# A change to a kernel

A Trainium2 kernel in Tile for eight cores. Each change is traced through the code before it is run; then its result is given, and at the end why.

## The inputs

From the reference program:

~~~python
kernel_name = 'mk_conv_seq_d1_conv_nchw512_372756'
_drawn_inputs = setup_float32
def setup_float32(seed: int = 0):
    np.random.seed(seed)
    _w = jnp.asarray
    def _rec_inputs():
        import jax
        import jax.numpy as jnp
        _gk = jax.random.key(0)
        x = 7.22e-05 + 1 * jax.random.normal(jax.random.fold_in(_gk, 1), (16, 512, 32, 32), jnp.float32)
        return x
    x = _rec_inputs()
    def _L0_conv_setup():
        import jax, jax.numpy as jnp
        import numpy as np
        NUM_GROUPS = 32
        EPS = 1e-06
        NUM_HEADS = 8
        def group_norm32(x, gamma, beta):
            b, c, h, w = x.shape
            xf = x.astype(jnp.float32).reshape(b, NUM_GROUPS, -1)
            mean = xf.mean(axis=-1, keepdims=True)
            var = xf.var(axis=-1, keepdims=True)
            xn = ((xf - mean) * jax.lax.rsqrt(var + EPS)).reshape(b, c, h, w)
            xn = xn * gamma[None, :, None, None] + beta[None, :, None, None]
            return xn.astype(x.dtype)
        key = jax.random.key(0)
        ks = jax.random.split(key, 4)
        b, c, h, w = (16, 512, 32, 32)
        x = jax.random.normal(ks[0], (b, c, h, w), dtype=jnp.float32)
        w_qkv = jax.random.normal(ks[1], (3 * c, c), dtype=jnp.float32) * (1.0 / np.sqrt(c))
        b_qkv = jnp.zeros((3 * c,), dtype=jnp.float32)
        w_proj = jax.random.normal(ks[2], (c, c), dtype=jnp.float32) * (1.0 / np.sqrt(c))
        b_proj = jnp.zeros((c,), dtype=jnp.float32)
        gamma = jnp.ones((c,), dtype=jnp.float32)
        beta = jnp.zeros((c,), dtype=jnp.float32)
        return {'x': x, 'w_qkv': w_qkv, 'b_qkv': b_qkv, 'w_proj': w_proj, 'b_proj': b_proj, 'gamma': gamma, 'beta': beta}
    _L0_conv_all = _L0_conv_setup()
    _L0_conv_in = {k: v for k, v in _L0_conv_all.items() if k in ('w_qkv', 'b_qkv', 'w_proj', 'b_proj', 'gamma', 'beta', )}
    del _L0_conv_all
    return {
        "x": x,
        "L0_conv_w_qkv": _L0_conv_in["w_qkv"],
        "L0_conv_b_qkv": _L0_conv_in["b_qkv"],
        "L0_conv_w_proj": _L0_conv_in["w_proj"],
        "L0_conv_b_proj": _L0_conv_in["b_proj"],
        "L0_conv_gamma": _L0_conv_in["gamma"],
        "L0_conv_beta": _L0_conv_in["beta"],
    }
def setup_float32(seed=0):
    import zlib
    import numpy as np
    out = dict(_drawn_inputs(seed))
    spreads = {'L0_conv_b_qkv': (0.0, 0.1),
     'L0_conv_b_proj': (0.0, 0.1),
     'L0_conv_gamma': (1.0, 0.2),
     'L0_conv_beta': (0.0, 0.1)}
    factors = {}
    for name, (base, spread) in spreads.items():
        noise = np.random.default_rng([zlib.crc32(name.encode()), seed]).standard_normal(out[name].shape)
        drawn = base * np.exp(spread * noise) if base else spread * noise
        out[name] = jnp.asarray(drawn.astype(out[name].dtype))
    for name, factor in factors.items():
        out[name] = (out[name] * factor).astype(out[name].dtype)
    return out
def setup_inputs():
    return {k: jnp.asarray(v).astype(jnp.bfloat16) for k, v in setup_float32(0).items()}
~~~

## The kernel

This version passes the check below.

~~~python
import concourse.bass as bass
import concourse.tile as tile
from concourse import mybir
from concourse.masks import make_identity
from concourse.libnrt import PhysicalAddress
from concourse.kernels.custom_comms.operand import get_peer_info
BF = mybir.dt.bfloat16
F32 = mybir.dt.float32
ACT = mybir.ActivationFunctionType
OP = mybir.AluOpType
ET = mybir.EngineType
L2P = {PhysicalAddress.from_phys(p).to_logical(): PhysicalAddress.from_phys(p) for p in range(128)}
NB = 2
NT = 4
HW = 1024
SCALE = 0.125
EPS = 1e-6
SLICES = {0: [(0, 512), (512, 512)], 1: [(0, 512), (512, 256), (768, 256)]}
def input_shard_spec():
    return {"x": (("core_a", "core_b", "hbm"), None, None, None)}
class Step:
    __slots__ = ("b", "si", "n0", "ns", "pair", "ms", "unit")
class Unit:
    __slots__ = ("b", "si", "n0", "ns", "pair", "steps", "idx", "ptiles")
def build_units():
    units = []
    for b in range(NB):
        combos = []
        for si, (n0, ns) in enumerate(SLICES[b]):
            for pair in range(4):
                combos.append((si, n0, ns, pair))
        for si, n0, ns, pair in combos:
            u = Unit()
            u.b, u.si, u.n0, u.ns, u.pair, u.idx = b, si, n0, ns, pair, len(units)
            u.steps = []
            u.ptiles = {}
            units.append(u)
    steps = []
    for u in units:
        per = 512 // u.ns
        for m0 in range(0, 8, per):
            s = Step()
            s.b, s.si, s.n0, s.ns, s.pair, s.unit = u.b, u.si, u.n0, u.ns, u.pair, u
            s.ms = list(range(m0, m0 + per))
            u.steps.append(len(steps))
            steps.append(s)
    return units, steps
def kernel(tc, ins, outs):
    nc = tc.nc
    out = outs[0]
    x, wqkv, bqkv = ins["x"], ins["L0_conv_w_qkv"], ins["L0_conv_b_qkv"]
    wproj, bproj = ins["L0_conv_w_proj"], ins["L0_conv_b_proj"]
    gamma, beta = ins["L0_conv_gamma"], ins["L0_conv_beta"]
    units, steps = build_units()
    pieces = [(b, si, n0, ns) for b in range(NB) for si, (n0, ns) in enumerate(SLICES[b])]
    land = {}
    for b, si, n0, ns in pieces:
        land[b, si] = nc.dram_tensor(f"land_{b}_{si}", [8, 128, NT * ns], BF)
    from contextlib import ExitStack
    with ExitStack() as st:
        def pool(name, bufs=1, **kw):
            return st.enter_context(tc.tile_pool(name=name, bufs=bufs, **kw))
        const = pool("const")
        psS = pool("psS", 2, space=bass.MemoryType.PSUM)
        psM = pool("psM", 4, space=bass.MemoryType.PSUM)
        ppool = pool("ppool", 34)
        work = pool("work", 2)
        opool = pool("opool", 3)
        xs = [const.tile([128, NT, HW], BF, name=f"x{b}") for b in range(NB)]
        xn = [const.tile([128, NT, HW], BF, name=f"xn{b}") for b in range(NB)]
        wT = const.tile([128, NT, 1536], BF, name="wT")
        wpT = const.tile([128, NT, 512], BF, name="wpT")
        qk = [[const.tile([128, 2, HW], BF, name=f"qk{b}_{p}") for p in range(4)] for b in range(NB)]
        vv = [[const.tile([128, 8, 65], BF, name=f"v{b}_{m}") for m in range(8)] for b in range(NB)]
        ident = const.tile([128, 128], BF, name="ident")
        gmat = const.tile([128, 128], F32, name="gmat")
        par = const.tile([24, 128], BF, name="par")
        parT = const.tile([128, 24], F32, name="parT")
        bvb = const.tile([128, 512], BF, name="bvb")
        rzall = const.tile([128, 128], F32, name="rzall")
        def xsrc(b, t):
            return x[b, t * 128:(t + 1) * 128].rearrange("p h w -> p (h w)")
        for t in range(NT):
            nc.sync.dma_start(out=xs[0][:, t], in_=xsrc(0, t))
        nc.gpsimd.dma_start(out=par[0:4], in_=gamma.rearrange("(t p) -> t p", p=128))
        nc.gpsimd.dma_start(out=par[4:8], in_=beta.rearrange("(t p) -> t p", p=128))
        nc.gpsimd.dma_start(out=par[8:12], in_=bproj.rearrange("(t p) -> t p", p=128))
        nc.gpsimd.dma_start(out=par[12:24], in_=bqkv.rearrange("(t p) -> t p", p=128))
        for k in range(NT):
            nc.sync.dma_start(out=wT[:, k, 0:1024], in_=wqkv[0:1024, k * 128:(k + 1) * 128], transpose=True)
        for k in range(NT):
            nc.sync.dma_start(out=wT[:, k, 1024:1536], in_=wqkv[1024:1536, k * 128:(k + 1) * 128], transpose=True)
        for k in range(NT):
            nc.sync.dma_start(out=wpT[:, k, :], in_=wproj[:, k * 128:(k + 1) * 128], transpose=True)
        nc.sync.dma_start(out=bvb[:], in_=bqkv[1024:1536].rearrange("(a n) -> a n", a=1).to_broadcast([128, 512]))
        nc.sync.dma_start(out=xs[1][:], in_=x[1].rearrange("(t p) h w -> p t (h w)", p=128))
        st.enter_context(tc.manual_schedule(engines={ET.PE, ET.DVE, ET.Activation, ET.Pool}))
        make_identity(nc, ident[:])
        nc.gpsimd.memset(gmat[:], 1.0 / 16)
        nc.gpsimd.affine_select(out=gmat[:].rearrange("p (g j) -> p g j", j=16), in_=gmat[:].rearrange("p (g j) -> p g j", j=16),
                                pattern=[[-16, 8], [0, 16]], compare_op=OP.is_ge, fill=0.0, base=0, channel_multiplier=1)
        nc.gpsimd.affine_select(out=gmat[:].rearrange("p (g j) -> p g j", j=16), in_=gmat[:].rearrange("p (g j) -> p g j", j=16),
                                pattern=[[16, 8], [0, 16]], compare_op=OP.is_ge, fill=0.0, base=15, channel_multiplier=-1)
        for b in range(NB):
            for m in range(8):
                nc.gpsimd.memset(vv[b][m][:, :, 64:65], 1.0)
        def mm_tile(shape, dtype, name):
            return psM.tile(shape, dtype, name=name, tag="mm")
        wm = const.tile([128, 512], BF, name="wm")
        nc.vector.memset(wm[:], 0.0)
        epst = const.tile([128, 1], F32, name="epst")
        nc.vector.memset(epst[:], EPS)
        sq = const.tile([128, 1], F32, name="sq")
        nc.scalar.activation(sq[:], epst[:], ACT.Sqrt)
        def warm(n):
            wps = mm_tile([128, 512], F32, "wps")
            for i in range(n):
                nc.tensor.matmul(wps[:], wm[:, 0:128], wm[:], start=True, stop=True)
        warm(24)
        ptp = mm_tile([128, 24], BF, "ptp")
        nc.tensor.transpose(ptp[:], par[:], ident[0:24, 0:24])
        gT, bT, bpT, bqT = parT[:, 0:4], parT[:, 4:8], parT[:, 8:12], parT[:, 12:24]
        st2s = [const.tile([128, NT + 1, 2], F32, name=f"st2_{b}") for b in range(NB)]
        abt = [const.tile([128, 2, NT], F32, name=f"ab{b}") for b in range(NB)]
        def stat_tiles(b, halves):
            bss = {}
            for t, hs in halves:
                bss[t] = work.tile([128, 2, 6], F32, name=f"bs{t}")
                for h in hs:
                    nc.vector.bn_stats(bss[t][:, h], xs[b][:, t, h * 512:(h + 1) * 512])
            for t, hs in halves:
                nc.vector.bn_aggr(st2s[b][:, t], bss[t][:, 0:len(hs)].rearrange("p a f -> p (a f)"))
            for t, hs in halves:
                mt = st2s[b][:, t, 0:1]
                nc.vector.scalar_tensor_tensor(st2s[b][:, t, 1:2], mt, mt, st2s[b][:, t, 1:2], op0=OP.mult, op1=OP.add)
                if len(hs) == 1:
                    nc.vector.tensor_scalar(st2s[b][:, t], st2s[b][:, t], 0.5, None, op0=OP.mult)
        def stat_act(b, t, col, lo):
            junk = work.tile([128, HW], BF, name="junk")
            src = xs[b][:, t, lo:HW]
            nc.scalar.activation(junk[:, lo:HW], src, ACT.Identity, scale=1.0 / HW, accum_out=st2s[b][:, col, 0:1])
            nc.scalar.activation(junk[:, lo:HW], src, ACT.Square, scale=1.0 / 32, accum_out=st2s[b][:, col, 1:2])
        def stat_fin(b):
            st2 = st2s[b]
            gp = mm_tile([128, NT, 2], F32, "gp")
            nc.tensor.matmul(gp[:].rearrange("p t k -> p (t k)"), gmat[:], st2[:, 0:NT].rearrange("p t k -> p (t k)"), start=True, stop=(b == 1))
            if b == 0:
                nc.tensor.matmul(gp[:, NT - 1], gmat[:], st2[:, NT], start=False, stop=True)
            gs = work.tile([128, NT, 2], F32, name="gs")
            nc.vector.tensor_copy(gs[:], gp[:])
            var = work.tile([128, NT], F32, name="var")
            nc.vector.tensor_tensor(var[:], gs[:, :, 0], gs[:, :, 0], op=OP.mult)
            nc.vector.tensor_tensor(var[:], gs[:, :, 1], var[:], op=OP.subtract)
            rstd = work.tile([128, NT], F32, name="rstd")
            if b == 0:
                nc.vector.tensor_scalar(var[:], var[:], 0.0, None, op0=OP.max)
                nc.scalar.activation(rstd[:], var[:], ACT.Sqrt, bias=epst[:])
                nc.vector.reciprocal(rstd[:], rstd[:])
            else:
                nc.vector.tensor_scalar(var[:], var[:], 0.0, EPS, op0=OP.max, op1=OP.add)
                ri = rstd[:].bitcast(mybir.dt.int32)
                nc.vector.tensor_scalar(ri, var[:].bitcast(mybir.dt.int32), 1, None, op0=OP.logical_shift_right)
                nc.vector.tensor_scalar(ri, ri, -1, 0x5F3759DF, op0=OP.mult, op1=OP.add)
                tmp = work.tile([128, NT], F32, name="tmp")
                for _ in range(3):
                    nc.gpsimd.tensor_tensor(tmp[:], rstd[:], rstd[:], op=OP.mult)
                    nc.gpsimd.tensor_tensor(tmp[:], tmp[:], var[:], op=OP.mult)
                    nc.gpsimd.tensor_scalar(tmp[:], tmp[:], -0.5, 1.5, op0=OP.mult, op1=OP.add)
                    nc.gpsimd.tensor_tensor(rstd[:], rstd[:], tmp[:], op=OP.mult)
            a, bb = abt[b][:, 0], abt[b][:, 1]
            eng = nc.vector if b == 0 else nc.gpsimd
            eng.tensor_tensor(a, rstd[:], gT, op=OP.mult)
            eng.tensor_tensor(bb, gs[:, :, 0], a, op=OP.mult)
            eng.tensor_tensor(bb, bT, bb, op=OP.subtract)
        def xnorm(b, t):
            a, bb = abt[b][:, 0], abt[b][:, 1]
            if b == 0 and t == 1:
                nc.scalar.activation(xn[b][:, t], xs[b][:, t], ACT.Identity, bias=bb[:, t:t + 1], scale=a[:, t:t + 1])
            elif b == 0:
                nc.vector.tensor_scalar(xn[b][:, t], xs[b][:, t], a[:, t:t + 1], bb[:, t:t + 1], op0=OP.mult, op1=OP.add)
            else:
                nc.gpsimd.tensor_scalar(xn[b][:, t], xs[b][:, t], a[:, t:t + 1], bb[:, t:t + 1], op0=OP.mult, op1=OP.add)
        stat_act(0, 1, 1, 0)
        stat_act(0, 3, 4, 512)
        stat_tiles(0, [(0, (0, 1)), (2, (0, 1)), (3, (0,))])
        nc.vector.tensor_copy(parT[:], ptp[:])
        stat_fin(0)
        warm(9)
        for t in (0, 2, 3, 1):
            xnorm(0, t)
        KORD = (0, 2, 3, 1)
        def f_qk(b, pair, which, half):
            def go():
                ps = mm_tile([128, 512], F32, "qkps")
                ot = which * 4 + pair
                for k in KORD:
                    nc.tensor.matmul(ps[:], wT[:, k, ot * 128:(ot + 1) * 128], xn[b][:, k, half * 512:(half + 1) * 512],
                                     start=(k == KORD[0]), stop=(k == KORD[-1]))
                nc.vector.tensor_scalar(qk[b][pair][:, which, half * 512:(half + 1) * 512], ps[:], bqT[:, ot:ot + 1], None, op0=OP.add)
            return go
        def f_v(b, m):
            def go():
                ps = mm_tile([128, 512], F32, "vps")
                for k in range(NT):
                    nc.tensor.matmul(ps[:], xn[b][:, k, m * 128:(m + 1) * 128], wT[:, k, 1024:1536],
                                     start=(k == 0), stop=(k == NT - 1))
                nc.vector.tensor_tensor(vv[b][m][:, :, 0:64], ps[:].rearrange("p (h d) -> p h d", d=64),
                                        bvb[:].rearrange("p (h d) -> p h d", d=64), op=OP.add)
            return go
        o_tiles = {}
        oT_tiles = {}
        avs = {}
        zoff = [0]
        def f_av(u, e, j):
            nt = u.ns // 128
            def go():
                if j == 0:
                    avs[u.idx, e] = mm_tile([128, 512], F32, "av")
                av = avs[u.idx, e]
                for m in range(8):
                    pt, off = u.ptiles[m]
                    nc.tensor.matmul(av[:, j * 65:(j + 1) * 65], pt[:, e, off + j * 128: off + (j + 1) * 128],
                                     vv[u.b][m][:, u.pair * 2 + e, :], start=(m == 0), stop=(m == 7))
                if j == nt - 1:
                    z0 = zoff[0]
                    zoff[0] += nt
                    if e == 0:
                        o_tiles[u.idx] = opool.tile([128, nt, 128], BF, name="o", tag="o")
                    rz = rzall[:, z0:z0 + nt].rearrange("p (n a) -> p n a", a=1)
                    avv = av[:, 0:nt * 65].rearrange("p (n d) -> p n d", d=65)
                    nc.vector.reciprocal(rz, avv[:, :, 64:65])
                    nc.vector.tensor_tensor(o_tiles[u.idx][:, :, e * 64:(e + 1) * 64], avv[:, :, 0:64],
                                            rz.to_broadcast([128, nt, 64]), op=OP.mult)
            return go
        def f_tr(u):
            nt = u.ns // 128
            def go():
                key = (u.b, u.si)
                if key not in oT_tiles:
                    oT_tiles[key] = opool.tile([128, 4, u.ns], BF, name=f"oT{u.ns}", tag="oT")
                tp = mm_tile([128, u.ns], BF, "trps")
                for j in range(nt):
                    nc.tensor.transpose(tp[:, j * 128:(j + 1) * 128], o_tiles[u.idx][:, j], ident[:])
                nc.vector.tensor_copy(oT_tiles[key][:, u.pair], tp[:])
            return go
        y_tiles = {}
        def f_proj(b, si, n0, ns, ct):
            def go():
                key = (b, si)
                if ct == 0:
                    y_tiles[key] = opool.tile([128, NT, ns], BF, name=f"y{ns}", tag="y")
                ps = mm_tile([128, ns], F32, "pjps")
                for k in range(NT):
                    nc.tensor.matmul(ps[:], wpT[:, k, ct * 128:(ct + 1) * 128], oT_tiles[key][:, k], start=(k == 0), stop=(k == NT - 1))
                nc.vector.scalar_tensor_tensor(y_tiles[key][:, ct], ps[:], bpT[:, ct:ct + 1], xs[b][:, ct, n0:n0 + ns], op0=OP.add, op1=OP.add)
                if ct == NT - 1:
                    send(b, si, n0, ns)
            return go
        piece_no = {(b, si): i for i, (b, si, _, _) in enumerate(pieces)}
        cc = st.enter_context(tc.collective(replica_groups=[list(range(8))], shared_outs=[l[:] for l in land.values()], sems=len(pieces)))
        first = [True]
        def send(b, si, n0, ns):
            recv = cc.sems[piece_no[b, si]]
            y = y_tiles[b, si]
            ld = land[b, si]
            for arm in tc.SwitchCoreId(engines=[ET.Pool, ET.SP], n=128):
                r = arm.logical % 8
                base = arm.logical - r
                if r != 0:
                    pi = get_peer_info(arm.pa, L2P[base])
                    cc.remote_dma(ld[r], y[:].rearrange("p t n -> p (t n)"), remote_sem=recv, pid=pi.peer_pid,
                                  routing_id=pi.peer_routing_id, dma_engine_mask=pi.peer_dma_mask)
                else:
                    if first[0]:
                        cc.wait_entry_barrier(synchronizes=[])
                    tot = sum(bin(get_peer_info(L2P[base + q], arm.pa).peer_dma_mask).count("1") for q in range(1, 8))
                    nc.sync.dma_start(out=out[b].rearrange("(t p) h w -> p t (h w)", p=128)[:, :, n0:n0 + ns], in_=y[:])
                    cc.wait_inc(recv, tot, acquire=[ld[:]])
                    for q in range(1, 8):
                        nc.sync.dma_start(out=out[q * 2 + b].rearrange("(t p) h w -> p t (h w)", p=128)[:, :, n0:n0 + ns],
                                          in_=ld[q].rearrange("p (t n) -> p t n", t=NT))
            first[0] = False
        MM = 0.263
        fill = []
        avq = []
        other = {}
        nsteps = len(steps)
        first_unit = {}
        for u in units:
            first_unit.setdefault((u.b, u.pair), u.steps[0])
        bstart = {0: 0, 1: min(u.steps[0] for u in units if u.b == 1)}
        vdone = [0, 0]
        def add(rel, dl, cost, fn, vb=None):
            fill.append([rel, dl, len(fill), cost, fn, vb])
        B1REL = 30
        half1 = {}
        for u in units:
            if u.n0 >= 512:
                half1.setdefault((u.b, u.pair), u.steps[0])
        for b in range(NB):
            for pair in range(4):
                st0 = first_unit[b, pair]
                for half in range(2):
                    for which in (1, 0):
                        if b == 0 and pair == 0 and half == 0:
                            continue
                        dl = half1[b, pair] - 3 if (half == 1 and which == 0) else st0 + 4 * half - 3
                        add(0 if b == 0 else B1REL, dl, 4 * MM, f_qk(b, pair, which, half))
            for m in range(8):
                add(0 if b == 0 else B1REL, bstart[b] + 10 + m, 4 * MM, f_v(b, m), b)
        lastu = {}
        for u in units:
            lastu[u.b, u.si] = u
            end = u.steps[-1] + 1
            nt = u.ns // 128
            n = len(u.steps)
            for e in range(2):
                for j in range(nt):
                    i = len(avq)
                    avq.append((end, i + (n + 2 if i >= 64 else max(16, min(24, 24 - (i - 16) * 8 // 24))), u, f_av(u, e, j), e == 1 and j == nt - 1))
        for t in range(NT):
            other.setdefault(12 + 3 * t, []).append(lambda t=t: stat_tiles(1, [(t, (0, 1))]))
        other.setdefault(24, []).append(lambda: stat_fin(1))
        for t in range(NT):
            other.setdefault(25, []).append(lambda t=t: xnorm(1, t))
        S = {}
        def emit_qk(s):
            stp = steps[s]
            t = psS.tile([128, 2, 512], F32, name="s", tag="s")
            S[s] = t
            for i, m in enumerate(stp.ms):
                for e in range(2):
                    q = qk[stp.b][stp.pair]
                    nc.tensor.matmul(t[:, e, i * stp.ns:(i + 1) * stp.ns], q[64 * e:64 * e + 64, 1, m * 128:(m + 1) * 128],
                                     q[64 * e:64 * e + 64, 0, stp.n0:stp.n0 + stp.ns], start=True, stop=True)
        def emit_exp(s):
            stp = steps[s]
            p = ppool.tile([128, 2, 512], BF, name="p", tag="p")
            nc.scalar.activation(p[:], S[s][:], ACT.Exp, scale=SCALE)
            for i, m in enumerate(stp.ms):
                stp.unit.ptiles[m] = (p, i * stp.ns)
        PAV, PQK, SW = 0.27, 0.27, 0.22
        future = {}
        for u in units:
            e = max(a[1] for a in avq if a[2] is u)
            future["tr", u.idx] = (e + 2, u.ns // 128 * 0.066)
            if lastu[u.b, u.si] is u:
                for ct in range(4):
                    future["pj", u.b, u.si, ct] = (e + 4 + ct * u.ns // 512, 4 * MM * u.ns / 512)
        def rate(s):
            items = [(a[1], PAV) for a in avq] + [(f[1], f[3]) for f in fill] + list(future.values())
            items.sort()
            best, w = 0.0, 0.0
            for d, c in items:
                w += c
                best = max(best, w / max(1, (min(d, nsteps) - s) // 2 + 1))
            return best
        later = []
        def emit_av(s):
            _, _, u, fn, last = avq.pop(0)
            later.append((1, fn))
            if last:
                d, c = future.pop(("tr", u.idx))
                add(s + 1, s + 2, c, f_tr(u))
                if lastu[u.b, u.si] is u:
                    for ct in range(4):
                        d, c = future.pop(("pj", u.b, u.si, ct))
                        add(s + 3, s + 4 + ct * u.ns // 512, c, f_proj(u.b, u.si, u.n0, u.ns, ct))
        for which in (1, 0):
            f_qk(0, 0, which, 0)()
        emit_qk(0)
        emit_qk(1)
        budget = 0.0
        for s in range(1, nsteps, 2):
            emit_exp(s - 1)
            emit_exp(s)
            budget = min(budget, 0.6) + rate(s)
            for q in (s - 1, s):
                for fn in other.pop(q, []):
                    fn()
            while True:
                cand = [f for f in fill if f[0] <= s]
                f = min(cand, key=lambda f: (f[1], f[2])) if cand else None
                a = avq[0] if avq and avq[0][0] <= s - 1 and vdone[avq[0][2].b] == 8 else None
                if f is not None and (f[1] <= s or (budget >= f[3] * 0.6 and not (a and a[1] <= f[1]))):
                    fill.remove(f)
                    if f[5] is not None:
                        vdone[f[5]] += 1
                    later.append((2 if f[3] < 0.4 else 0, f[4]))
                    budget -= f[3]
                elif a is not None and (a[1] <= s or budget >= PAV / 2):
                    emit_av(s)
                    budget -= PAV
                else:
                    break
            for _, fn in sorted(later, key=lambda it: it[0]):
                fn()
            later.clear()
            for q in (s + 1, s + 2):
                if q < nsteps:
                    emit_qk(q)
        while avq:
            emit_av(nsteps)
        for _, fn in later:
            fn()
        for f in sorted(fill, key=lambda f: (f[1], f[2])):
            f[4]()
~~~

## The check

Each version is built for the chip and then run in the instruction-level simulator with its race detector on. The run must end, and the outputs must be finite and agree with the reference within bounds. A version can fail by a data race, a semaphore race, a deadlock, NaN or inf, wrong values, a read of memory that it has not written, or a refusal by the build. The simulator fills memory that was never written with NaN and refuses most reads of bytes that still belong to an earlier tile. Tile gives a tile its slot at its first write; tiles of one tag take their slots in the order in which the code first writes them, while other ready work may be reordered; a deadlock over slots is found when the kernel is built. The race detector takes semaphore waits and drains, with what follows from them, as order. Queue order serves between TensorE's matmuls and transposes, except in the row-tile case below; on another engine it does not order a compute instruction's write after an earlier compute instruction's read, whatever the distance. It also counts as data races, when nothing orders them, two engines on one PSUM bank and 32-partition quadrant, reads included; two matmuls from different row tiles of one tiling mode into one bank and quadrant; and two Pool instructions in which different Q7 cores both read or both write the same 16 partitions, the cores being counted from each operand's start partition. A wait on an engine's compute instruction covers its earlier compute instructions. Most reads of SBUF or PSUM bytes last written under another tensor's name are refused, padding included.

## Change 1, to the kernel above

~~~diff
--- before.py
+++ after.py
@@ -198,39 +198,96 @@
                                      start=(k == KORD[0]), stop=(k == KORD[-1]))
                 nc.vector.tensor_scalar(qk[b][pair][:, which, half * 512:(half + 1) * 512], ps[:], bqT[:, ot:ot + 1], None, op0=OP.add)
             return go
-        def f_v(b, m):
-            def go():
-                ps = mm_tile([128, 512], F32, "vps")
-                for k in range(NT):
-                    nc.tensor.matmul(ps[:], xn[b][:, k, m * 128:(m + 1) * 128], wT[:, k, 1024:1536],
-                                     start=(k == 0), stop=(k == NT - 1))
+        sync = mybir.DependencyInfo(mybir.DependencyClass.Sync, mybir.DependencyReason.DATA)
+        fscr = const.tile([1, 1], F32, name="fscr")
+        def fence(mms):
+            f = nc.vector.memset(fscr[:], 0.0)
+            for m in mms:
+                tc.add_manual_dep(f.ins, m.ins.name, sync, reason="row tiles share a bank")
+            return f
+        def after(mm, f):
+            tc.add_manual_dep(mm.ins, f.ins.name, sync, reason="row tiles share a bank")
+        def f_pair(items, name):
+            state = {}
+            def go(ph):
+                if ph == 0:
+                    state["ps"] = [mm_tile([128, 512], F32, name) for _ in range(2)]
+                ps = state["ps"]
+                last = [None, None]
+                for ki in range(NT):
+                    for e in range(2):
+                        r = 64 * (e ^ ph)
+                        k, lhsT, rhs, ncol = items[e][0](ki)
+                        mm = nc.tensor.matmul(ps[e][:, 0:ncol], lhsT[r:r + 64], rhs[r:r + 64], start=(ph == 0 and ki == 0), stop=(ph == 1 and ki == NT - 1))
+                        last[e] = mm
+                        if ph == 1 and ki == 0:
+                            after(mm, state["fence"])
+                if ph == 0:
+                    state["fence"] = fence(last)
+                else:
+                    for e in range(2):
+                        items[e][1](ps[e])
+            return go
+        def i_qk(b, pair, which, half):
+            ot = which * 4 + pair
+            def mm(ki):
+                k = KORD[ki]
+                return k, wT[:, k, ot * 128:(ot + 1) * 128], xn[b][:, k, half * 512:(half + 1) * 512], 512
+            def ev(ps):
+                nc.vector.tensor_scalar(qk[b][pair][:, which, half * 512:(half + 1) * 512], ps[:], bqT[:, ot:ot + 1], None, op0=OP.add)
+            return mm, ev
+        def i_v(b, m):
+            def mm(k):
+                return k, xn[b][:, k, m * 128:(m + 1) * 128], wT[:, k, 1024:1536], 512
+            def ev(ps):
                 nc.vector.tensor_tensor(vv[b][m][:, :, 0:64], ps[:].rearrange("p (h d) -> p h d", d=64),
                                         bvb[:].rearrange("p (h d) -> p h d", d=64), op=OP.add)
-            return go
+            return mm, ev
         o_tiles = {}
         oT_tiles = {}
+        y_tiles = {}
+        zoff = [0]
+        def i_proj(b, si, n0, ns, ct):
+            key = (b, si)
+            def mm(k):
+                return k, wpT[:, k, ct * 128:(ct + 1) * 128], oT_tiles[key][:, k], ns
+            def ev(ps):
+                if ct == 0:
+                    y_tiles[key] = opool.tile([128, NT, ns], BF, name=f"y{ns}", tag="y")
+                nc.vector.scalar_tensor_tensor(y_tiles[key][:, ct], ps[:, 0:ns], bpT[:, ct:ct + 1], xs[b][:, ct, n0:n0 + ns], op0=OP.add, op1=OP.add)
+                if ct == NT - 1:
+                    send(b, si, n0, ns)
+            return mm, ev
         avs = {}
-        zoff = [0]
-        def f_av(u, e, j):
+        def f_av(u, ph, j):
             nt = u.ns // 128
             def go():
-                if j == 0:
-                    avs[u.idx, e] = mm_tile([128, 512], F32, "av")
-                av = avs[u.idx, e]
+                if ph == 0 and j == 0:
+                    avs[u.idx] = {"ps": [mm_tile([128, 512], F32, "av") for _ in range(2)]}
+                av = avs[u.idx]["ps"]
+                last = [None, None]
                 for m in range(8):
                     pt, off = u.ptiles[m]
-                    nc.tensor.matmul(av[:, j * 65:(j + 1) * 65], pt[:, e, off + j * 128: off + (j + 1) * 128],
-                                     vv[u.b][m][:, u.pair * 2 + e, :], start=(m == 0), stop=(m == 7))
-                if j == nt - 1:
+                    for e in range(2):
+                        r = 64 * (e ^ ph)
+                        mm = nc.tensor.matmul(av[e][:, j * 65:(j + 1) * 65], pt[r:r + 64, e, off + j * 128: off + (j + 1) * 128],
+                                              vv[u.b][m][r:r + 64, u.pair * 2 + e, :], start=(ph == 0 and m == 0 and j == 0),
+                                              stop=(ph == 1 and m == 7 and j == nt - 1))
+                        last[e] = mm
+                        if ph == 1 and m == 0 and j == 0:
+                            after(mm, avs[u.idx]["fence"])
+                if ph == 0 and j == nt - 1:
+                    avs[u.idx]["fence"] = fence(last)
+                if ph == 1 and j == nt - 1:
                     z0 = zoff[0]
-                    zoff[0] += nt
-                    if e == 0:
-                        o_tiles[u.idx] = opool.tile([128, nt, 128], BF, name="o", tag="o")
-                    rz = rzall[:, z0:z0 + nt].rearrange("p (n a) -> p n a", a=1)
-                    avv = av[:, 0:nt * 65].rearrange("p (n d) -> p n d", d=65)
-                    nc.vector.reciprocal(rz, avv[:, :, 64:65])
-                    nc.vector.tensor_tensor(o_tiles[u.idx][:, :, e * 64:(e + 1) * 64], avv[:, :, 0:64],
-                                            rz.to_broadcast([128, nt, 64]), op=OP.mult)
+                    zoff[0] += 2 * nt
+                    o_tiles[u.idx] = opool.tile([128, nt, 128], BF, name="o", tag="o")
+                    for e in range(2):
+                        rz = rzall[:, z0 + e * nt:z0 + (e + 1) * nt].rearrange("p (n a) -> p n a", a=1)
+                        avv = av[e][:, 0:nt * 65].rearrange("p (n d) -> p n d", d=65)
+                        nc.vector.reciprocal(rz, avv[:, :, 64:65])
+                        nc.vector.tensor_tensor(o_tiles[u.idx][:, :, e * 64:(e + 1) * 64], avv[:, :, 0:64],
+                                                rz.to_broadcast([128, nt, 64]), op=OP.mult)
             return go
         def f_tr(u):
             nt = u.ns // 128
@@ -238,23 +295,14 @@
                 key = (u.b, u.si)
                 if key not in oT_tiles:
                     oT_tiles[key] = opool.tile([128, 4, u.ns], BF, name=f"oT{u.ns}", tag="oT")
-                tp = mm_tile([128, u.ns], BF, "trps")
+                tp = [mm_tile([128, nt, 64], BF, "trps") for _ in range(2)]
                 for j in range(nt):
-                    nc.tensor.transpose(tp[:, j * 128:(j + 1) * 128], o_tiles[u.idx][:, j], ident[:])
-                nc.vector.tensor_copy(oT_tiles[key][:, u.pair], tp[:])
-            return go
-        y_tiles = {}
-        def f_proj(b, si, n0, ns, ct):
-            def go():
-                key = (b, si)
-                if ct == 0:
-                    y_tiles[key] = opool.tile([128, NT, ns], BF, name=f"y{ns}", tag="y")
-                ps = mm_tile([128, ns], F32, "pjps")
-                for k in range(NT):
-                    nc.tensor.matmul(ps[:], wpT[:, k, ct * 128:(ct + 1) * 128], oT_tiles[key][:, k], start=(k == 0), stop=(k == NT - 1))
-                nc.vector.scalar_tensor_tensor(y_tiles[key][:, ct], ps[:], bpT[:, ct:ct + 1], xs[b][:, ct, n0:n0 + ns], op0=OP.add, op1=OP.add)
-                if ct == NT - 1:
-                    send(b, si, n0, ns)
+                    for h in range(2):
+                        r = slice(64 * h, 64 * h + 64)
+                        nc.tensor.transpose(tp[h][:, j], o_tiles[u.idx][r, j], ident[r, r])
+                dst = oT_tiles[key][:, u.pair].rearrange("p (n h c) -> p n h c", h=2, c=64)
+                for h in range(2):
+                    nc.vector.tensor_copy(dst[:, :, h], tp[h][:])
             return go
         piece_no = {(b, si): i for i, (b, si, _, _) in enumerate(pieces)}
         cc = st.enter_context(tc.collective(replica_groups=[list(range(8))], shared_outs=[l[:] for l in land.values()], sems=len(pieces)))
@@ -298,26 +346,28 @@
             if u.n0 >= 512:
                 half1.setdefault((u.b, u.pair), u.steps[0])
         for b in range(NB):
+            need = {}
             for pair in range(4):
                 st0 = first_unit[b, pair]
-                for half in range(2):
-                    for which in (1, 0):
-                        if b == 0 and pair == 0 and half == 0:
-                            continue
-                        dl = half1[b, pair] - 3 if (half == 1 and which == 0) else st0 + 4 * half - 3
-                        add(0 if b == 0 else B1REL, dl, 4 * MM, f_qk(b, pair, which, half))
-            for m in range(8):
-                add(0 if b == 0 else B1REL, bstart[b] + 10 + m, 4 * MM, f_v(b, m), b)
+                need[pair, 1, 0] = need[pair, 0, 0] = st0
+                need[pair, 1, 1] = st0 + 4
+                need[pair, 0, 1] = half1[b, pair]
+            groups = [((0, 1, 0), (0, 0, 0)), ((0, 1, 1), (1, 1, 0)), ((1, 0, 0), (1, 1, 1)), ((2, 1, 0), (2, 0, 0)), ((2, 1, 1), (3, 1, 0)),
+                      ((3, 0, 0), (3, 1, 1)), ((0, 0, 1), (1, 0, 1)), ((2, 0, 1), (3, 0, 1))]
+            for g in groups[1 if b == 0 else 0:]:
+                add(0 if b == 0 else B1REL, min(need[k] for k in g) - 2, 4 * MM, f_pair([i_qk(b, *k) for k in g], "qkps"))
+            for m in range(0, 8, 2):
+                add(0 if b == 0 else B1REL, bstart[b] + 11 + m, 4 * MM, f_pair([i_v(b, m), i_v(b, m + 1)], "vps"), b)
         lastu = {}
         for u in units:
             lastu[u.b, u.si] = u
             end = u.steps[-1] + 1
             nt = u.ns // 128
             n = len(u.steps)
-            for e in range(2):
+            for ph in range(2):
                 for j in range(nt):
                     i = len(avq)
-                    avq.append((end, i + (n + 2 if i >= 64 else max(16, min(24, 24 - (i - 16) * 8 // 24))), u, f_av(u, e, j), e == 1 and j == nt - 1))
+                    avq.append((end, i + (n + 2 if i >= 64 else max(16, min(24, 24 - (i - 16) * 8 // 24))), u, f_av(u, ph, j), ph * nt + j))
         for t in range(NT):
             other.setdefault(12 + 3 * t, []).append(lambda t=t: stat_tiles(1, [(t, (0, 1))]))
         other.setdefault(24, []).append(lambda: stat_fin(1))
@@ -343,65 +393,95 @@
         future = {}
         for u in units:
             e = max(a[1] for a in avq if a[2] is u)
-            future["tr", u.idx] = (e + 2, u.ns // 128 * 0.066)
             if lastu[u.b, u.si] is u:
-                for ct in range(4):
-                    future["pj", u.b, u.si, ct] = (e + 4 + ct * u.ns // 512, 4 * MM * u.ns / 512)
+                for ct in range(0, 4, 2):
+                    future["pj", u.b, u.si, ct] = (e + 6 + ct * u.ns // 512, 4 * MM * u.ns / 512)
         def rate(s):
-            items = [(a[1], PAV) for a in avq] + [(f[1], f[3]) for f in fill] + list(future.values())
+            items = [(a[1], PAV) for a in avq] + list(future.values())
+            for f in fill:
+                items += [(f[1] - 2, f[3]), (f[1], f[3])]
+            items += [(s, o[3]) for o in opened]
             items.sort()
             best, w = 0.0, 0.0
             for d, c in items:
                 w += c
                 best = max(best, w / max(1, (min(d, nsteps) - s) // 2 + 1))
             return best
-        later = []
-        def emit_av(s):
-            _, _, u, fn, last = avq.pop(0)
-            later.append((1, fn))
-            if last:
-                d, c = future.pop(("tr", u.idx))
-                add(s + 1, s + 2, c, f_tr(u))
-                if lastu[u.b, u.si] is u:
-                    for ct in range(4):
-                        d, c = future.pop(("pj", u.b, u.si, ct))
-                        add(s + 3, s + 4 + ct * u.ns // 512, c, f_proj(u.b, u.si, u.n0, u.ns, ct))
+        opened = []
+        pend_tr = []
+        def unit_done(u, s):
+            pend_tr.append(u)
+            if lastu[u.b, u.si] is u:
+                for ct in range(0, 4, 2):
+                    d, c = future.pop(("pj", u.b, u.si, ct))
+                    add(s + 3, s + 4 + ct * u.ns // 512, c, f_pair([i_proj(u.b, u.si, u.n0, u.ns, ct + q) for q in range(2)], "pjps"))
         for which in (1, 0):
             f_qk(0, 0, which, 0)()
         emit_qk(0)
         emit_qk(1)
         budget = 0.0
-        for s in range(1, nsteps, 2):
-            emit_exp(s - 1)
-            emit_exp(s)
+        for s in range(1, nsteps + 20, 2):
+            drain = s >= nsteps
+            if not drain:
+                emit_exp(s - 1)
+                emit_exp(s)
+            elif not (avq or fill or opened or pend_tr):
+                break
             budget = min(budget, 0.6) + rate(s)
             for q in (s - 1, s):
                 for fn in other.pop(q, []):
                     fn()
+            fills, av, trs = [], [], []
+            while opened:
+                f = opened.pop(0)
+                fills.append((f, 1))
+                budget -= f[3]
+            trs = list(pend_tr)
+            pend_tr.clear()
+            nopen = 0
+            closed = False
             while True:
-                cand = [f for f in fill if f[0] <= s]
+                cand = [f for f in fill if f[0] <= s and nopen == 0 and len(fills) < 2]
                 f = min(cand, key=lambda f: (f[1], f[2])) if cand else None
-                a = avq[0] if avq and avq[0][0] <= s - 1 and vdone[avq[0][2].b] == 8 else None
-                if f is not None and (f[1] <= s or (budget >= f[3] * 0.6 and not (a and a[1] <= f[1]))):
+                a = avq[0] if avq and avq[0][0] <= s - 1 and vdone[avq[0][2].b] == 8 and not closed and len(av) < 6 else None
+                if f is not None and (drain or f[1] - 2 <= s or (budget >= f[3] * 0.6 and not (a and a[1] <= f[1] - 2))):
                     fill.remove(f)
-                    if f[5] is not None:
-                        vdone[f[5]] += 1
-                    later.append((2 if f[3] < 0.4 else 0, f[4]))
+                    fills.append((f, 0))
+                    nopen += 1
+                    opened.append(f)
                     budget -= f[3]
-                elif a is not None and (a[1] <= s or budget >= PAV / 2):
-                    emit_av(s)
+                elif a is not None and (drain or a[1] <= s or budget >= PAV / 2):
+                    avq.pop(0)
+                    av.append(a)
                     budget -= PAV
+                    if a[4] == 2 * a[2].ns // 128 - 1:
+                        closed = True
+                        unit_done(a[2], s)
                 else:
                     break
-            for _, fn in sorted(later, key=lambda it: it[0]):
-                fn()
-            later.clear()
+            nph = 0
+            while nph < len(av) and av[nph][4] < av[nph][2].ns // 128:
+                nph += 1
+            first_av = [] if trs else (av[:nph] if 0 < nph < len(av) else av)
+            rest_av = av if trs else (av[nph:] if 0 < nph < len(av) else [])
+            def do_fill(f, ph):
+                f[4](ph)
+                if ph == 1 and f[5] is not None:
+                    vdone[f[5]] += 2
+            for u in trs:
+                f_tr(u)()
+            if len(fills) == 2:
+                do_fill(*fills[0])
+                for a in av:
+                    a[3]()
+                do_fill(*fills[1])
+            else:
+                for a in first_av:
+                    a[3]()
+                for f in fills:
+                    do_fill(*f)
+                for a in rest_av:
+                    a[3]()
             for q in (s + 1, s + 2):
                 if q < nsteps:
                     emit_qk(q)
-        while avq:
-            emit_av(nsteps)
-        for _, fn in later:
-            fn()
-        for f in sorted(fill, key=lambda f: (f[1], f[2])):
-            f[4]()
~~~

### Trace

1. The hunks in diff order.
 - `f_v` is removed. `fscr`, `fence`, `after`, `f_pair`, `i_qk`, `i_v` and `i_proj` are added: K=128 matmuls are split into two 64-row passes, over two PSUM tiles of tag "mm".
 - `f_av` takes a phase `ph`: two "av" tiles per unit, evacuated together.
 - `f_tr` uses two [128, nt, 64] tiles of tag "mm", one per row half.
 - `f_proj` becomes `i_proj` inside `f_pair`.
 - Fills are paired, with new deadlines; `avq` carries `ph * nt + j`.
 - `rate`, `opened`, `pend_tr` and the main loop are rewritten. A fill opens in one trip and closes in the next.

2. Row tiles. In phase 0, `r = 64 * (e ^ ph)` gives ps[0] rows 0-63 and ps[1] rows 64-127; phase 1 swaps them. Does anything order the two row tiles on one bank? `fence(last)` makes a Vector memset wait on the last matmul of each bank, and `after(mm, state["fence"])` holds both first phase-1 matmuls. Matmuls complete in program order by the Trainium skill's TensorE page, so the last one covers its pass. This closes for `f_pair`, and likewise for `f_av`, whose fence follows phase 0 at j = nt-1.

3. Accumulation bits in `f_av`. `start=(ph == 0 and m == 0 and j == 0)` clears the bank's bits once; j=1..3 use other columns, whose bits are clear, so their first write overwrites and later ones add. The Trainium skill's PSUM page gives exactly this idiom. Closed.

4. `f_tr` operands. `o_tiles[u.idx][r, j]` is 64 x 128 and `ident[r, r]` is a 64 x 64 identity on the same rows; the output is [128, 64]. Each half has its own tile, so the row tiles use different banks. `dst[:, :, h]` puts channel halves at c and 64+c, matching the old layout. Closed.

5. PSUM slots. `psS` takes 2 slots of two banks and `psM` 4 of one bank, eight banks in all. Under tag "mm", an open fill holds 2 and an open av unit holds 2, so both together hold all four. `f_tr` runs after its unit closed, beside at most one open fill: 4. Where `fills` has two entries, the closing one is issued first, then av, then the opening one: 4. Does any other "mm" tile start while a fill and a unit are both open? `stat_fin(1)` does: `gp = mm_tile(...)`, registered by `other.setdefault(24, [])` and called at s=25, before any fill or av of that trip. The state left by s=23 therefore decides.

6. Fill deadlines for b=0: g1 2, g2 6, v0 11, v2 13, g3 14, v4 15, v6 17, g4 18, g5 22, g6 30, g7 46. The cost is c = 1.052 per pass; PAV is 0.27. `rate` is a maximum over deadlines.
 - s=1: rate 2c = 2.104, g1 opens, budget 1.052.
 - s=3: 0.6+2.104, g1 closes, g2 opens, 0.600.
 - s=5: rate 13c/7 = 1.954, v0 opens, 0.450.
 - s=7: 11c/6 = 1.929, v2 opens, 0.274.
 - s=9: 9c/5 = 1.894, g3 opens, 0.064.
 - s=11: 7c/4 = 1.841, v4 opens, -0.199.
 - s=13: 5c/3 = 1.753, v4 closes, 0.502; v6 needs 0.631 and is not forced (15 > 13), so nothing opens.

7. Is g4 then late? Step 20 needs it, and its matmuls are issued at the end of s=19.
 - s=15: v6 is forced and opens.
 - s=17: v6 closes, g4 opens (16 <= 17). Budget 0.6+3c-2c = 1.652. `vdone[0]` was 6 when tested, so no av; it becomes 8 after the close.
 - s=19: g4 closes, before `emit_qk(20)`.
 The suspicion of an unwritten `qk` half closes here.

8. First av work.
 - s=19: rate 2.104, budget 0.6+2.104-1.052 = 1.652. `avq[0]` has deadline 24, which is not <= 20, so g5 opens: 0.600. Items 0 and 1 of unit 0 are taken: 0.060. Issue order: g4 closes, av 0 and 1 open two tiles, g5 opens two.
 - s=21: near deadlines give only c, but far ones matter. Up to d=88 there remain av items 2..78 (77 x 0.27 = 20.79), passes of g6 and g7 (4c), first-batch projections at 56, 58, 85, 87 (4c), ten b=1 fills (20c) and the opened g5 (c): 20.79 + 29c = 51.30, over (67//2+1) = 34, which is 1.509. Budget 0.060+1.509-1.052 = 0.517. g6 needs 0.631: no. Items 2 and 3 are taken: -0.023. g5 closes.

9. The trip s=23. The same sum without g5 and items 2, 3 is 49.71/33 = 1.506; budget 1.483.
 - f is g6 with f[1]-2 = 28; a is item 4 with deadline 28, so `a[1] <= f[1] - 2` blocks g6. Item 4 is taken: 1.213.
 - a is item 5, deadline 29, no longer blocking; 1.213 >= 0.631, so g6 opens: 0.161.
 - Item 5 is taken since 0.161 >= 0.135: -0.109. Loop ends.
 `av` holds items with `a[4]` 4 and 5, phase 1 at j=0 and 1. `fills` has one entry, so av goes first, then g6 phase 0 takes two tiles. Unit 0 still needs items 6 and 7, and its evacuation happens only at `ph == 1 and j == nt - 1`. Whether item 5 is taken does not alter that.

10. The trip s=25. `other.pop(24)` calls `stat_fin(1)`. Its first instruction on `gp` is a TensorE matmul and needs a fifth "mm" slot. The four holders:
 - two av tiles of unit 0, released after items 6 and 7 and the Vector reads that follow;
 - two tiles of g6, released after `f[4](1)`.
 All those matmuls are traced later in the same trip. `tc.manual_schedule(engines={ET.PE, ...})` keeps TensorE in written order, so they stand behind the `gp` matmul. The matmul waits for a slot that only instructions behind it can free: a cycle.

11. Could it be avoided? Reordering does not apply to TensorE here, and a tile's slot comes at its first write in written order for one tag. The tightest budget comparison that matters is g6 at s=21, 0.517 against 0.631; at s=23 it is 1.213 against 0.631. The old code never kept an "mm" tile open while needing four others: its fills were single tiles finished in one call.

12. Remaining places. `rzall` uses 2*nt columns per unit, 128 in total over 16 units: fits. `fscr` adds 4 bytes before padding: small. `y_tiles` is first written at ct=0, before ct=1, since e=0 is evacuated first.

13. Weighing. The row-tile ordering, accumulation and `qk` timing close. The slot cycle at `stat_fin(1)` follows from the fixed written order, with no dependence on run timing, and is met when the kernel is built. The forecast is a deadlock over PSUM slots.

Verdict before the run: it deadlocks (chance of passing: 5 in 100).

### Result

The version deadlocked.

~~~text
concourse.bass_interp.DeadlockException: Deadlock detected!
Tile gp_748 (needed by I-749, InstMatmult from kernel.py::146) is waiting for a slot of tag 'mm' of pool 'psM' (bufs=4); all of that tag's slots are held by av_582, av_583, qkps_727, qkps_728.
If the tiles on a line above must be live at the same time, raise bufs= for their tag or give some of them another tag.
Core 0, ins I-751, InstTensorCopy from kernel.py::150 deadlocked waiting for instruction I-749, InstMatmult from kernel.py::146 to complete in instruction I-751
Core 0, ins I-753, InstTensorTensor from kernel.py::152 deadlocked waiting for instruction I-751, InstTensorCopy from kernel.py::150 to complete in instruction I-753
Core 0, ins I-754, InstTensorTensor from kernel.py::153 deadlocked waiting for instruction I-751, InstTensorCopy from kernel.py::150 to complete in instruction I-754
Core 0, ins I-754, InstTensorTensor from kernel.py::153 deadlocked waiting for instruction I-753, InstTensorTensor from kernel.py::152 to complete in instruction I-754
Core 0, ins I-756, InstTensorScalarPtr from kernel.py::160 deadlocked waiting for instruction I-754, InstTensorTensor from kernel.py::153 to complete in instruction I-756
Core 0, ins I-757, InstTensorScalarPtr from kernel.py::162 deadlocked waiting for instruction I-756, InstTensorScalarPtr from kernel.py::160 to complete in instruction I-757
Core 0, ins I-758, InstTensorScalarPtr from kernel.py::163 deadlocked waiting for instruction I-757, InstTensorScalarPtr from kernel.py::162 to complete in instruction I-758
Core 0, ins I-760, InstTensorTensor from kernel.py::166 deadlocked waiting for instruction I-758, InstTensorScalarPtr from kernel.py::163 to complete in instruction I-760
Core 0, ins I-761, InstTensorTensor from kernel.py::167 deadlocked waiting for instruction I-756, InstTensorScalarPtr from kernel.py::160 to complete in instruction I-761
Core 0, ins I-761, InstTensorTensor from kernels/ti
~~~

## Trying a fix

Step 10 found it: gp_748 is the tile of `stat_fin(1)`, needed by I-749; av_582 and av_583 are the open unit, qkps_727 and qkps_728 the open fill. A repair can take a slot outside "mm"; tag "s" offers one, its tiles already read by exponentials written earlier.

~~~diff
--- before.py
+++ after.py
@@ -143,5 +143,5 @@
         def stat_fin(b):
             st2 = st2s[b]
-            gp = mm_tile([128, NT, 2], F32, "gp")
+            gp = psS.tile([128, NT, 2], F32, name="gp", tag="s")
             nc.tensor.matmul(gp[:].rearrange("p t k -> p (t k)"), gmat[:], st2[:, 0:NT].rearrange("p t k -> p (t k)"), start=True, stop=(b == 1))
             if b == 0:
~~~

At s=25 both "s" tiles are read by exponentials written before `stat_fin(1)`. The `gp` matmul waits only for them, and the Vector copy into `gs` frees the slot for a later `emit_qk`, so no cycle remains and PSUM stays at eight banks. "mm" peaks at four. What the deadlock may have hidden is a race between row tiles, or a fill for b=1 closing after its `qk` half is needed; both seem less likely than a pass. Chance of passing: 73 in 100.

The patched version passed the check.

The run confirms that the build no longer deadlocks and the check passes; nothing was run on a chip. The patch cures the fault and keeps all of the change. It gives up part of the score prefetch: a slot of tag "s" is held until `gs` is copied, so a later `emit_qk` can wait for it. The forecast's "waits only for them" is false: the `gp` matmul also waits for the statistics in `st2s`.

## Why change 1 failed

The rule, from the tile language: a new tile of a tag whose slots are all held waits at its first write until one of them is released, and a `tc.manual_schedule` region that orders TensorE keeps its TensorE instructions in written order, so where that first write is a TensorE instruction of the region, no TensorE instruction written after it there, and nothing that waits for one, can free a slot for it.

The kernel before change 1 also called `stat_fin(1)` at 24. There each fill's single tile was allocated and evacuated in one call, and only one av tile stayed open across trips, so a slot of `mm` could always come free.

On a chip. The build stops while the instructions are being ordered, so no program exists and nothing reaches a chip.

The trace in hindsight. The forecast was right, with the right cause. Steps 8 to 10 decided it, by the budget recount and the place of `stat_fin(1)` at the top of its trip.

Step 12 is false in "over 16 units": batch 0 has 8 units and batch 1 has 4 + 8, so 20; the 128 columns still hold (8*8 + 4*8 + 8*4).

Step 10 is false in "All those matmuls are traced later in the same trip": at s=25 the rate is 48.11/32 = 1.503, so the budget is -0.109+1.503-1.052 = 0.342. Item 6 leaves 0.072, below the 0.135 that item 7 needs, and its deadline is 31, so item 7 is left to s=27. It still stands behind the `gp` matmul on PE, so the cycle is the same.

Step 11 is false in calling g6 at s=21 the tightest budget comparison that matters. There item 2 has deadline 26, and items 3 and 4 have 27 and 28, all at most `f[1] - 2` = 28, so `not (a and a[1] <= f[1] - 2)` keeps g6 shut while any of them is `avq[0]`, whatever the budget is then.

Step 4 is wrong to call the two parts "channel halves". The partitions of `o_tiles` are positions, so `dst[:, :, h]` takes halves of each block of 128 positions; the layout does match the old one.

The failing build settled only the slot question. The patched version passes the check with the row-tile, accumulation and fill-timing lines unchanged, which agrees with steps 2, 3 and 7. No step rested on left-out lines.

To carry over. When a change keeps PSUM tiles of one tag open across loop trips, count the open tiles at every other call that takes that tag, including side work emitted at the top of a trip, against its `bufs`, with TensorE in written order.
